# A change to a kernel

A Trainium2 kernel in raw Bass. Each change is traced through the code before it is run; then its result is given, and at the end why.

## The inputs

From the reference program:

~~~python
kernel_name = 'mk_decoder_preln_d2_seqx_r4_f83c89'
~~~

The reference program's inputs, by name, type and shape:

~~~text
x: float32 [16, 256, 256]
ctx_1024: float32 [16, 77, 256]
L0_attn_Wq_w: float32 [256, 256]
L0_attn_Wq_b: float32 [256]
L0_attn_Wk_w: float32 [256, 256]
L0_attn_Wk_b: float32 [256]
L0_attn_Wv_w: float32 [256, 256]
L0_attn_Wv_b: float32 [256]
L0_attn_convq_w: float32 [256, 256, 3]
L0_attn_convq_b: float32 [256]
L0_attn_convk_w: float32 [256, 256, 3]
L0_attn_convk_b: float32 [256]
L0_attn_qproj_w: float32 [256, 512]
L0_attn_qproj_b: float32 [256]
L0_attn_kproj_w: float32 [256, 512]
L0_attn_kproj_b: float32 [256]
L0_attn_tau1_w: float32 [512, 1, 3]
L0_attn_tau1_b: float32 [512]
L0_attn_tau2_w: float32 [16, 512, 1]
L0_attn_tau2_b: float32 [16]
L0_attn_del1_w: float32 [512, 1, 3]
L0_attn_del1_b: float32 [512]
L0_attn_del2_w: float32 [16, 512, 1]
L0_attn_del2_b: float32 [16]
L0_attn_out_w: float32 [256, 256]
L0_attn_out_b: float32 [256]
L0_xattn_Wq: float32 [256, 256]
L0_xattn_bq: float32 [256]
L0_xattn_Wk: float32 [256, 256]
L0_xattn_bk: float32 [256]
L0_xattn_Wv: float32 [256, 256]
L0_xattn_bv: float32 [256]
L0_xattn_Wp: float32 [256, 256]
L0_xattn_bp: float32 [256]
L0_ffn_W_router: float32 [8, 256]
L0_ffn_b_router: float32 [8]
L0_ffn_experts_inter: float32 [8, 256, 1024]
L0_ffn_experts_out: float32 [8, 1024, 256]
L1_attn_Wq: float32 [256, 256]
L1_attn_Wk: float32 [256, 256]
L1_attn_Wv: float32 [256, 256]
L1_attn_Wo: float32 [256, 256]
L1_xattn_w_cq: float32 [256]
L1_xattn_b_cq: float32 []
L1_xattn_w_c: float32 [256]
L1_xattn_b_c: float32 []
L1_xattn_w_q: float32 [256]
L1_xattn_b_q: float32 []
L1_xattn_W_l: float32 [256, 1024]
L1_xattn_b_l: float32 [256]
L1_ffn_gate_query: float32 [16, 256]
L1_ffn_log_temp: float32 []
L1_ffn_w1: float32 [16, 256, 1024]
L1_ffn_b1: float32 [16, 1024]
L1_ffn_w2: float32 [16, 1024, 256]
L1_ffn_b2: float32 [16, 256]
~~~

## The kernel

This version passes the check below. Parts that the changes do not touch are left out, as marked.

~~~python
from contextlib import ExitStack
import numpy as np
import concourse.bass as bass
from concourse import mybir
F32 = mybir.dt.float32
F16 = mybir.dt.float16
BF16 = mybir.dt.bfloat16
U32 = mybir.dt.uint32
ALU = mybir.AluOpType
ACT = mybir.ActivationFunctionType
AX = mybir.AxisListType
P = 128
B, S, D = 16, 256, 256
NT = S // P
TILES = B * NT
# ... lines 16 to 39 left out
class Order:
    def __init__(self, eng, sem):
        self.eng, self.sem, self.n = eng, sem, 0
    def step(self, ins):
        ins.then_inc(self.sem, 1)
        self.n += 1
        return self.n
    def wait(self, n=None):
        n = self.n if n is None else n
        if n:
            self.eng.wait_ge(self.sem, n)
    def restart(self):
        self.wait()
        self.eng.sem_clear(self.sem)
        self.n = 0
# ... lines 55 to 63 left out
        self.before, self.now = before, now
        self.after = None if now is None else now + 1
# ... lines 66 to 71 left out
def in_parities(eng, body, n=B // 2):
    body(0, Turn(0, 1), None, True)
    with eng.Fori(0, n // 2 - 1) as k:
        one, two, three = (eng.snap(k * 2 + m) for m in (1, 2, 3))
        body(1, Turn(one, two), Turn(eng.snap(k * 2), one), True)
        body(0, Turn(two, three), Turn(one, two), True)
    body(1, Turn(n - 1, n), Turn(n - 2, n - 1), False)
    return Turn(n - 1, n)
def stagger(eng, twins, front, half):
    def both(this, after, w_before):
# ... lines 82 to 86 left out
    both(first, second, None)
    with eng.Fori(1, B // 2 - 1) as i:
        this = Turn(i, eng.snap(i + 1))
        both(this, Turn(this.now, eng.snap(i + 2)), Turn(i - 1, i))
    both(last, None, Turn(last.before - 1, last.before))
    half(twins[1], last, None, None, last)
def stagger_ahead(eng, twins, front, half):
    def both(this, after, w_before):
# ... lines 95 to 99 left out
    both(first, second, None)
    with eng.Fori(1, B // 2 - 1) as i:
        this = Turn(i, eng.snap(i + 1))
        both(this, Turn(this.now, eng.snap(i + 2)), Turn(i - 1, i))
    both(last, None, Turn(last.before - 1, last.before))
# ... lines 105 to 108 left out
def split_product(pe, out, left, right, first, last):
    for n, (a, b) in enumerate(((0, 0), (0, 1), (1, 0))):
        mm = pe.matmul(out, left[a], right[b], start=first and n == 0, stop=last and n == 2)
    return mm
def keep_busy(pe, mem, bank, n):
    for _ in range(n):
        pe.matmul(bank.rearrange("p (r c) -> p r c", c=P), mem.ident16[:, :],
                  mem.ident16[:, :].unsqueeze(1).to_broadcast([P, 4, P]), start=True, stop=True)
def tiles(t, n=NT):
    return t.rearrange("p (n w) -> p n w", n=n)
def const_table():
    i = np.arange(P)
    c = {}
    c["ident"] = np.eye(P)
# ... lines 123 to 139 left out
    c["expert_base"] = np.tile(np.arange(E0) * CAP0, (P, TILES))
    c["expert_number"] = np.tile(np.arange(E0), (P, TILES))
    c["count"] = np.tile(i, (P, 1))
# ... lines 143 to 167 left out
def attention_weights(nc, mem, dram):
    with ExitStack() as ctx:
        sig = Signals(nc, ctx)
        raw = ctx.enter_context(nc.sbuf_tensor("fold_raw", [P, WA_COLS], F32))
        mid = ctx.enter_context(nc.sbuf_tensor("fold_mid", [P, 2 * KT * TAPS * D], F32))
        lb = ctx.enter_context(nc.sbuf_tensor("fold_lb", [P, 2 * KT * 3 * P], F32))
        cb = ctx.enter_context(nc.sbuf_tensor("fold_cb", [P, 2 * KT * P], F32))
# ... lines 175 to 180 stand in the diff
            return raw[:, a:z]
        mid_v = mid[:, :].rearrange("p (s h k o) -> p s h k o", s=2, h=KT, k=TAPS)
        lb_v = lb[:, :].rearrange("p (s h v t) -> p s h v t", s=2, h=KT, v=3)
        cb_v = cb[:, :].rearrange("p (s h t) -> p s h t", s=2, h=KT)
        taps = mem.const("taps").rearrange("p (v t) -> p v t", v=3)
# ... lines 186 to 188 left out
        with nc.Block() as block:
            @block.scalar
            def _(act):
                m = 0
                for s, (side, fold, bias) in enumerate(sides):
                    for k in range(TAPS):
                        for jh in range(KT):
                            act.wait_ge(sig["fold_made"], m + 1)
                            act.activation(part(fold[0], jh, k), banks[m % 4][:, 0:D], ACT.Copy
                                           ).then_inc(sig["fold_high"], 1)
# ... lines 199 to 204 stand in the diff
                sp.dma_start(mem.consts[:, :], dram["consts"]).then_inc(sig["small_loaded"], 16)
                sp.dma_start(mem.cols[:, :], dram["cols"]).then_inc(sig["small_loaded"], 16)
                sp.dma_start(mem.bias[:, :], dram["bias"].broadcast_to([P, BIAS_COLS])).then_inc(sig["small_loaded"], 16)
                sp.dma_start(raw[:, WA_COLS // 2:], dram["wa"][:, WA_COLS // 2:]).then_inc(sig["k_loaded"], 16)
# ... lines 209 to 213 left out
            def _(pe):
                n = 0
                for s, (side, fold, bias) in enumerate(sides):
# ... lines 217 to 231 left out
                for s, (side, fold, bias) in enumerate(sides):
# ... lines 233 to 244 left out
                for s, (side, fold, bias) in enumerate(sides):
# ... lines 246 to 252 left out
                                          start=k == 0 and ih == 0, stop=False)
                        for mh in range(KT):
                            mm = pe.matmul(out, cb_v[:, s, mh, :], tail[:, mh, :], start=False, stop=mh == KT - 1)
                        mm.then_inc(sig["bias_made"], 1)
# ... lines 257 to 264 stand in the diff
                    head = tiles(w(side + "_head"), KT)
                    for k in range(TAPS):
                        for ih in range(KT):
                            dve.wait_ge(sig["mid_made"], n + 1)
# ... lines 269 to 285 left out
                for s, (side, fold, bias) in enumerate(sides):
                    for k in range(TAPS):
                        for jh in range(KT):
                            high, low = (part(f, jh, k) for f in fold)
                            dve.wait_ge(sig["fold_high"], m + 1)
# ... lines 291 to 296 stand in the diff
                                for t in range(4):
                                    statistics(4 * (m - FOLDS // 2) + t)
                for t in range(4 * (FOLDS // 2 + 1), TILES):
# ... lines 300 to 319 stand in the diff
                        dve.tensor_tensor(tiles(bias[:, :])[:, t, :], banks[4 + 2 * s + t][:, 0:D],
                                          mem.row("a_" + side), ALU.add)
            @block.gpsimd
            def _(pool):
                pool.wait_ge(sig["small_loaded"], 48)
                pool.tensor_copy(mem.ident16[:, :], mem.const("ident"))
# ... lines 326 to 341 left out
def variance(dve, order, stats, mean, var, tmp):
    st = stats[:, :].rearrange("p (t s) -> p t s", s=6)
    a, b, c = tmp[:3]
    dve.tensor_tensor(a, st[:, :, 1], st[:, :, 4], ALU.add)
    dve.tensor_tensor(b, st[:, :, 1], st[:, :, 4], ALU.subtract)
    order.step(dve.tensor_tensor(c, st[:, :, 2], st[:, :, 5], ALU.add))
    order.wait()
    order.step(dve.tensor_scalar(mean, a, 0.5, None, ALU.mult))
    order.wait()
    order.step(dve.tensor_tensor(a, b, b, ALU.mult))
    order.wait()
# ... lines 353 to 377 stand in the diff
        ins = dve.tensor_scalar(tiles(out)[:, t, :], mem.x[:, bass.ds(b * W2 + t * D, D)],
                                mem.mean[:, col], mem.rstd[:, col], ALU.subtract, ALU.mult)
    return ins
def transpose_entry(pe, mem, out, src):
    for h in range(KT):
        for t in range(NT):
            ins = pe.transpose(out[:, (h * NT + t) * P:(h * NT + t + 1) * P],
                               tiles(src)[:, t, h * P:(h + 1) * P], mem.const("ident"))
    return ins
def residual_add(dve, mem, b, now, ready, update, updated):
# ... lines 388 to 391 left out
    for t in range(NT):
        dve.bn_stats(mem.stats[:, bass.ds((b * NT + t) * 6, 6)], mem.x[:, bass.ds(b * W2 + t * D, D)])
# ... lines 394 to 397 left out
        ins = pe.transpose(o[:, c * P:(c + 1) * P], v[:, t, c, :], mem.ident16[:, :])
    return ins
def first_attention(nc, mem):
    with ExitStack() as ctx:
        sig = Signals(nc, ctx)
        folds = [[t[:, :].rearrange("p (h k o) -> p h k o", h=KT, k=TAPS) for t in parts]
                 for parts in (mem.fold_q, mem.fold_k)]
# ... lines 405 to 416 left out
        for p in range(2):
            def sb(name, cols, dt=F32):
                return ctx.enter_context(nc.sbuf_tensor(f"a_{name}{p}", [P, cols], dt))
# ... lines 420 to 449 left out
        with nc.Block() as block:
            @block.tensor
            def _(pe):
                def bias(out, n):
                    return pe.matmul(out, mem.ones[:, :], mem.bias_parts[:, n * D:(n + 1) * D], start=False, stop=True)
# ... lines 455 to 459 left out
                def project_v(u, i):
                    pe.wait_ge(u["x_parts_ready"], i.now)
                    pe.wait_ge(u["x_updated"], i.before)
                    for t in range(NT):
# ... lines 464 to 467 left out
                        mm = bias(u.high[:, t * D:(t + 1) * D], 0)
# ... lines 469 to 494 left out
                def sum_tau_delta(u, i):
                    pe.wait_ge(u["td_parts_ready"], i.now)
                    for t in range(NT):
                        for s in range(2):
                            mm = pe.matmul(u.low[:, (t * 2 + s) * H:(t * 2 + s + 1) * H],
                                           u.td_parts[:, s * S + t * P:s * S + (t + 1) * P], mem.const("quarters"),
# ... lines 501 to 510 left out
                def rows(u, i, s, before):
# ... lines 512 to 515 left out
                    elif s == 1 and before:
                        pe.wait_ge(other(u)["exp_done"], before.count(8, 8))
                    elif s >= 2:
# ... lines 519 to 530 left out
                def columns_of_scores(u, i, w, j, w_before, c):
# ... lines 532 to 537 left out
                    elif c == 1:
# ... lines 539 to 663 left out
            def _(act):
                def norm(u, i):
                    act.wait_ge(u["td_made"], i.before)
                    for t in range(NT):
                        col = bass.ds((i.before * 2 + u.p) * NT + t, 1)
                        ins = act.activation(tiles(u.xn[:, :])[:, t, :],
                                             mem.x[:, bass.ds((i.before * 2 + u.p) * W2 + t * D, D)], ACT.Identity,
                                             bias=mem.shift[:, col], scale=mem.rstd[:, col])
# ... lines 672 to 693 left out
                def exp_td(u, i):
                    act.wait_ge(u["td_logits"], i.now)
                    act.activation(u.td[:, :], u.td[:, :], ACT.Exp, scale=-1.0).then_inc(u["td_exp"], 1)
# ... lines 697 to 953 left out
def divide_by_sums(dve, u, now, order, o_bank, rec, on, floor=None):
# ... lines 955 to 965 left out
        ins = dve.tensor_tensor(tiles(on[:, :])[:, t, :].rearrange("p (h d) -> p h d", d=DH), o[:, :, 0:DH],
                                r.unsqueeze(2).to_broadcast([P, H, DH]), ALU.mult)
    ins.then_inc(u["on_ready"], 1)
def cross_attention(nc, mem, dram):
    with ExitStack() as ctx:
        sig = Signals(nc, ctx)
# ... lines 972 to 980 left out
        bias_parts, ones = (ctx.enter_context(nc.sbuf_tensor("b_" + n, [P, w], BF16))
                            for n, w in (("bias_parts", 4 * D), ("ones", P)))
        thirds = [ctx.enter_context(nc.sbuf_tensor(f"b_third{k}", [P, 4 * D], BF16)) for k in range(3)]
        left = ctx.enter_context(nc.sbuf_tensor("b_left", [P, 4 * D], F32))
        twins = []
        for p in range(2):
            def sb(name, cols, dt=F32):
                return ctx.enter_context(nc.sbuf_tensor(f"b_{name}{p}", [P, cols], dt))
# ... lines 989 to 1001 left out
        with nc.Block() as block:
# ... lines 1003 to 1010 left out
            def _(pe):
                def bias(out, name, rows=P):
# ... lines 1013 to 1018 left out
                def project_kv(u, i):
# ... lines 1020 to 1024 left out
                    bias(out, "x_kv", CTX).then_inc(u["kv_projected"], 1)
# ... lines 1026 to 1103 left out
            def _(act):
                act.preload_act_table(ACT.Exp)
                def norm(u, i):
                    act.wait_ge(u["xn_transposed"], i.before)
                    for t in range(NT):
                        col = bass.ds(i.before * 2 * NT + (u.p * NT + t), 1)
                        ins = act.activation(tiles(u.xn[:, :])[:, t, :],
                                             mem.x[:, bass.ds(i.before * 2 * W2 + (u.p * W2 + t * D), D)], ACT.Identity,
                                             bias=mem.shift[:, col], scale=mem.rstd[:, col])
# ... lines 1113 to 1200 left out
            def _(dve):
                order = Order(dve, sig["dve_step"])
                def split_bias(a, z):
                    here = mem.const("ident")
                    one, two, three = (t[:, a:z] for t in thirds)
                    rows, rest, parts = bias_rows[:, a:z], left[:, a:z], bias_parts[:, a:z]
                    order.step(dve.tensor_copy(one, rows))
                    order.wait()
                    order.step(dve.tensor_tensor(rest, rows, one, ALU.subtract))
                    order.wait()
                    order.step(dve.tensor_copy(two, rest))
                    order.wait()
                    dve.tensor_tensor(three, rest, two, ALU.subtract)
                    order.step(dve.tensor_scalar(parts, one, here[:, 0:1], None, ALU.mult))
                    for k, third in ((1, two), (2, three)):
                        order.wait()
                        ins = dve.scalar_tensor_tensor(out=parts, in0=third, scalar=here[:, k:k + 1], in1=parts,
                                                       op0=ALU.mult, op1=ALU.add)
                        if k == 1:
                            order.step(ins)
                    ins.then_inc(sig["bias_split"], 1)
# ... lines 1222 to 1261 left out
                def divide(u, i):
# ... lines 1263 to 1267 left out
                    for t in range(NT):
                        ins = dve.tensor_tensor(
                            u.o[:, t * D:(t + 1) * D].rearrange("p (h a d) -> p h a d", h=KT, d=DH),
                            u.weigh_bank[t][:, :, 0:P].rearrange("p h (a d) -> p h a d", d=DH),
                            u.rec_v[:, t, :, 0:8].unsqueeze(3).to_broadcast([P, KT, 8, DH]), ALU.mult)
# ... lines 1273 to 1281 left out
                def statistics(u, i):
                    dve.wait_ge(u["x_added"], i.now)
                    for t in range(NT):
                        at = value(dve, i.before * 2 + u.p) * NT + t
                        dve.bn_stats(mem.stats[:, bass.ds(at * 6, 6)], mem.x[:, bass.ds(at * D, D)])
                def front(w, j, v):
                    split_bias(0, 3 * D)
                    for u in twins:
                        dve.memset(u.v_v[:, :, P:NX], 1.0)
                        dve.tensor_copy(u.kv_v[:, :, NX:NW],
                                        mem.const("head_block")[:, P:NX].unsqueeze(1).to_broadcast([P, KT, 8]))
# ... lines 1293 to 1298 left out
                    split_bias(3 * D, 4 * D)
                    mask(w, j)
                    order.restart()
                def half(u, i, w, j, w_before, v):
# ... lines 1303 to 1318 left out
                    statistics(u, i)
# ... lines 1320 to 1322 left out
def routed_experts(nc, mem, dram):
    with ExitStack() as ctx:
        token = ctx.enter_context(nc.sbuf_tensor("c_token", [P, E0 * CAP0 // P], U32))
        with ExitStack() as early:
            logits = early.enter_context(nc.sbuf_tensor("c_logits", [P, TILES * E0], F32))
# ... lines 1328 to 1332 left out
class EntryLogits:
    R = 4
    def __init__(self, nc, mem, dram, name, xn, ctx, weights, experts, stored):
        def sb(n, cols):
            return ctx.enter_context(nc.sbuf_tensor(f"{name}_{n}", [P, cols], F32))
        self.mem, self.dram, self.experts, self.stored = mem, dram, experts, stored
        self.sig = Signals(nc, ctx)
# ... lines 1340 to 1348 left out
    def tensor(self, pe):
        sig, bank = self.sig, self.mem.banks
# ... lines 1351 to 1367 left out
        def turn_back(g):
# ... lines 1369 to 1371 left out
            for t in range(NT):
                mm = pe.transpose(bank[6 + g % 2][:, t * P:(t + 1) * P], self.by_expert[g % 2][:, t * P:(t + 1) * P],
                                  self.mem.const("ident"))
# ... lines 1375 to 1384 left out
        sig = self.sig
# ... lines 1386 to 1392 left out
        sig, mem, bank = self.sig, self.mem, self.mem.banks
# ... lines 1394 to 1418 left out
def router_logits(nc, mem, dram, xn, logits, stored):
    with ExitStack() as ctx:
        work = EntryLogits(nc, mem, dram, "c", xn, ctx, tiles(mem.w("router"), KT), E0, stored)
        by_entry = logits[:, :].rearrange("q (b t e) -> q b t e", t=NT, e=E0)
        with nc.Block() as block:
# ... lines 1424 to 1433 left out
            def _(dve):
                def finish(g, turned):
                    for t in range(NT):
                        ins = dve.tensor_tensor(by_entry[:, g * work.R:(g + 1) * work.R, t, :], turned[:, :, t, :],
                                                mem.row("router").unsqueeze(1).to_broadcast([P, work.R, E0]), ALU.add)
                    return ins
                work.vector(dve, finish)
def choose_experts(nc, mem, logits, token, stored):
    with ExitStack() as ctx:
        sig = Signals(nc, ctx)
        NE = TILES * E0
        def sb(name, cols):
            return ctx.enter_context(nc.sbuf_tensor("c_" + name, [P, cols], F32))
        w, cand, rest = sb("w", NE), sb("cand", NE), sb("rest", NE)
        sel = [sb(f"sel{k}", NE) for k in range(2)]
# ... lines 1449 to 1455 stand in the diff
        ST = E0 * CAP0 // P
# ... lines 1457 to 1462 stand in the diff
        def wide(t):
            return t[:, :].unsqueeze(2).to_broadcast([P, TILES, E0])
        number, base = mem.const("expert_number"), mem.const("expert_base")
        ap_v = [t[:, :].rearrange("p (t c) -> p t c", c=P) for t in at_place]
        it_v = [t[:, :].rearrange("p (t s c) -> p t s c", s=2, c=ST) for t in in_tile]
        with nc.Block() as block:
            @block.sync
            def _(sp):
                sp.wait_ge(stored, 16 * B)
            @block.scalar
# ... lines 1473 to 1478 stand in the diff
                pe.matmul(bank[0][:, 0:NE], mem.const("before"), chosen[:, :], start=True, stop=True)
                pe.matmul(bank[1][:, 0:NE], mem.const("taps")[:, 0:P], chosen[:, :], start=True,
# ... lines 1481 to 1486 stand in the diff
                mm.then_inc(sig["found"], 1)
            @block.vector
            def _(dve):
                order = Order(dve, sig["dve_step"])
# ... lines 1491 to 1497 stand in the diff
                do(dve.tensor_reduce(red[:, :], v(w), AX.X, ALU.add))
                do(dve.reciprocal(red[:, :], red[:, :]))
                do(dve.tensor_tensor(v(w), v(w), wide(red), ALU.mult))
                src = w
                for k in range(2):
                    do(dve.tensor_reduce(val[k][:, :], v(src), AX.X, ALU.max))
                    do(dve.tensor_tensor(v(cand), v(src), wide(val[k]), ALU.is_equal))
                    do(dve.scalar_tensor_tensor(out=cand[:, :], in0=cand[:, :], scalar=-64.0, in1=number, op0=ALU.mult,
                                                op1=ALU.add))
                    do(dve.tensor_reduce(red[:, :], v(cand), AX.X, ALU.min))
                    do(dve.tensor_tensor(v(sel[k]), v(cand), wide(red), ALU.is_equal))
                    if k == 0:
                        do(dve.scalar_tensor_tensor(out=rest[:, :], in0=sel[0][:, :], scalar=-2.0, in1=w[:, :],
                                                    op0=ALU.mult, op1=ALU.add))
                        src = rest
                do(dve.tensor_tensor(chosen[:, :], sel[0][:, :], sel[1][:, :], ALU.add))
                do(dve.scalar_tensor_tensor(out=chosen[:, :], in0=w[:, :], scalar=0.0, in1=chosen[:, :], op0=ALU.is_gt,
# ... lines 1515 to 1517 left out
                do(dve.tensor_copy(total[:, :], bank[1][:, 0:NE]))
                for e in range(E0):
                    ins = dve.tensor_tensor_scan(v(upto)[:, :, e], mem.const("taps")[:, 0:TILES], v(total)[:, :, e], 0.0,
                                                 ALU.mult, ALU.add)
                do(ins)
                do(dve.tensor_tensor(upto[:, :], upto[:, :], total[:, :], ALU.subtract))
                do(dve.tensor_tensor(pos[:, :], bank[0][:, 0:NE], upto[:, :], ALU.add))
                do(dve.scalar_tensor_tensor(out=keep[:, :], in0=pos[:, :], scalar=float(CAP0), in1=chosen[:, :],
                                            op0=ALU.is_lt, op1=ALU.mult))
                do(dve.tensor_tensor(pos[:, :], pos[:, :], base, ALU.add))
                for k in range(2):
                    do(dve.tensor_tensor(prod[:, :], sel[k][:, :], keep[:, :], ALU.mult))
                    do(dve.tensor_reduce(kept[:, :], v(prod), AX.X, ALU.add))
                    do(dve.tensor_tensor(prod[:, :], prod[:, :], pos[:, :], ALU.mult))
                    do(dve.tensor_reduce(slot[:, :], v(prod), AX.X, ALU.add))
# ... lines 1533 to 1546 stand in the diff
                    do(dve.tensor_scalar(it_v[k][:, :, 1, :], it_v[k][:, :, 0, :], mem.const("partition"), None, ALU.mult))
                    dve.tensor_tensor(it_v[k][:, :, 0, :], it_v[k][:, :, 0, :],
                                      count16[:, 0:TILES].unsqueeze(2).to_broadcast([P, TILES, ST]), ALU.mult
                                      ).then_inc(sig["one_hot"], 1)
                    dve.wait_ge(sig["one_hot"], k + 1)
                dve.wait_ge(sig["found"], 1)
                do(dve.tensor_copy(found[:, :], bank[2][:, 0:2 * ST]))
                do(dve.scalar_tensor_tensor(out=found[:, 0:ST], in0=found[:, 0:ST], scalar=float(P),
# ... lines 1555 to 1562 left out
def expert_blocks(nc, mem, dram, token):
# ... lines 1564 to 1566 left out
    with ExitStack() as ctx:
        sig = Signals(nc, ctx)
        def sb(name, cols, dt=F32):
            return ctx.enter_context(nc.sbuf_tensor("c_" + name, [P, cols], dt))
# ... lines 1571 to 1579 left out
        w1_v, xt_v = ([tiles(t[:, :], KT) for t in parts] for parts in (w1, xt))
        hid_v = [tiles(t[:, :], IT) for t in hid]
        w2_v = [[tiles(t[:, :], IT) for t in parts] for parts in w2]
        with nc.Block() as block:
# ... lines 1584 to 1607 left out
            def _(pe):
                def turn_slots(e, first):
                    pe.wait_ge(sig["gathered"], e.count(16 * CT, 16 * CT))
                    for k, (bk, h, at, n) in enumerate(TURNED):
                        if not first:
                            pe.wait_ge(sig["h_hi"], e.count(NH, k - 3) if k < 3 else e.before * NH)
                        for c in range(n):
                            ct = at + c
                            mm = pe.transpose(bank[bk][:, c * P:(c + 1) * P],
                                              xg[:, ct * D + h * P:ct * D + (h + 1) * P], mem.const("ident"))
# ... lines 1618 to 1647 left out
            def _(act):
                act.preload_act_table(ACT.Relu)
# ... lines 1650 to 1660 left out
                def expert(p, e, more):
                    act.wait_ge(sig["y_made"], e.count(CT, 0))
                    for n in range(NH):
# ... lines 1664 to 1667 left out
                        act.activation(h32[n % 4][:, :], src, ACT.Relu)
                        act.activation(hid_v[0][:, it, c * HALF:(c + 1) * HALF], src, ACT.Relu).then_inc(sig["h_hi"], 1)
# ... lines 1670 to 1736 left out
def linear_attention(nc, mem, dram):
    with ExitStack() as ctx:
        sig = Signals(nc, ctx)
# ... lines 1740 to 1751 left out
        one, eps = (ctx.enter_context(nc.sbuf_tensor("d_" + n, [P, 1], F32)) for n in ("one", "eps"))
        twins = []
        for p in range(2):
            def sb(name, cols, dt=F32):
                return ctx.enter_context(nc.sbuf_tensor(f"d_{name}{p}", [P, cols], dt))
# ... lines 1757 to 1764 left out
            u.stats, u.moments = sb("stats", NT * 6), sb("moments", NT * 2)
# ... lines 1766 to 1785 left out
        with nc.Block() as block:
            @block.tensor
            def _(pe):
# ... lines 1789 to 1843 left out
                def multiply_first(u, i):
# ... lines 1845 to 1848 left out
                    for c in range(4):
                        one, two = (product(u, 0, p, c) for p in range(2))
                    one.then_inc(u["multiplied0"], 1)
# ... lines 1852 to 1951 left out
            def _(act):
                act.preload_act_table_set("natural_log_exp_and_others")
                act.activation(w_half[0], w_in, ACT.Copy).then_inc(sig["w_high_made"], 1)
                def inverse_deviation(u, i):
                    act.wait_ge(u["var_ready"], i.now)
                    act.activation(u.log_var[:, :], u.var, ACT.Ln, bias=eps[:, :]).then_inc(u["log_ready"], 1)
                    act.wait_ge(u["log_ready"], i.now)
                    act.activation(u.rstd[:, :], u.log_var[:, :], ACT.Exp, scale=-0.5).then_inc(u["rstd_ready"], 1)
                def norm(u, i):
                    act.wait_ge(u["norm_ready"], i.now)
                    for t in range(NT):
                        ins = act.activation(tiles(u.xn[:, :])[:, t, :],
                                             mem.x[:, bass.ds((i.before * 2 + u.p) * W2 + t * D, D)], ACT.Identity,
                                             bias=u.shift[:, t:t + 1], scale=u.rstd[:, t:t + 1])
# ... lines 1966 to 1995 left out
                def mask(u, i, s):
# ... lines 1997 to 1999 left out
                    act.activation(prods[s][:, 4 * P:8 * P], u.ring_bank[1], ACT.Relu).then_inc(u["masked1"], 1)
# ... lines 2001 to 2107 left out
            def _(dve):
                order = Order(dve, sig["dve_step"])
                dve.tensor_copy(ident_b[:, :], mem.const("ident"))
# ... lines 2111 to 2130 left out
                def scales(u, i):
# ... lines 2132 to 2140 left out
                    ins.then_inc(u["var_ready"], 1)
                def shift(u, i):
# ... lines 2143 to 2171 left out
                def take_first_keys(u, i):
                    dve.wait_ge(u["kv_made"], i.now)
                    dve.tensor_tensor(u.kv_v, tiles(u.high, KT), mem.const("head_block32").unsqueeze(1)
                                      .to_broadcast([P, KT, 2 * P]), ALU.mult).then_inc(u["kv_ready"], 1)
# ... lines 2176 to 2257 left out
def coattention(nc, mem, dram):
    with ExitStack() as ctx:
        sig = Signals(nc, ctx)
# ... lines 2261 to 2269 left out
        for p in range(2):
            def sb(name, cols, dt=F32):
                return ctx.enter_context(nc.sbuf_tensor(f"e_{name}{p}", [P, cols], dt))
# ... lines 2273 to 2293 left out
        with nc.Block() as block:
# ... lines 2295 to 2396 left out
            def _(act):
                act.preload_act_table(ACT.Exp)
                def norm(q, i, done):
                    for u in twins:
                        act.wait_ge(u["q2c_made"], done)
                        for t in range(NT):
                            col = bass.ds(i.before * 2 * NT + (u.p * NT + t), 1)
                            ins = act.activation(tiles(u.xn[q][:, :])[:, t, :],
                                                 mem.x[:, bass.ds(i.before * 2 * W2 + (u.p * W2 + t * D), D)], ACT.Identity,
                                                 bias=mem.shift[:, col], scale=mem.rstd[:, col])
# ... lines 2407 to 2461 left out
            def _(dve):
# ... lines 2463 to 2486 left out
                def pair(q, i, ago, more):
# ... lines 2488 to 2507 left out
                    for u in twins:
# ... lines 2509 to 2511 left out
                        dve.reciprocal(u.e_sum[0:1, :], u.e_sum[0:1, :]).then_inc(u["e_sum_ready"], 1)
# ... lines 2513 to 2542 left out
GROUPS, EB = 2, B // 2
def sinkhorn_experts(nc, mem, dram, out):
    with ExitStack() as ctx:
        def sb(name, cols, dt=F32, c=ctx):
            return c.enter_context(nc.sbuf_tensor("f_" + name, [P, cols], dt))
# ... lines 2548 to 2558 left out
def gate_logits(nc, mem, dram, xn, out, logits, stored):
    with ExitStack() as ctx:
        sig = Signals(nc, ctx)
# ... lines 2562 to 2564 left out
        with nc.Block() as block:
            @block.sync
            def _(sp):
                work.sync(sp)
                sp.dma_start(out.rearrange("(t p) d -> p t d", p=P), tiles(mem.x[:, :], TILES)).then_inc(stored, 16)
# ... lines 2570 to 2577 left out
            def _(dve):
                def finish(g, turned):
                    if g == 0:
                        dve.wait_ge(sig["temp_ready"], 1)
                        dve.reciprocal(inv_temp[:, :], inv_temp[:, :]).then_inc(sig["inv_temp_ready"], 1)
# ... lines 2583 to 2586 left out
def sinkhorn(nc, mem, logits, affinity):
    STEPS, N = 6, EB * NT
    with ExitStack() as ctx:
        sig = Signals(nc, ctx)
        def sb(name, cols):
            return [ctx.enter_context(nc.sbuf_tensor(f"f_{name}{g}", [P, cols], F32)) for g in range(GROUPS)]
# ... lines 2593 to 2675 left out
def choose_tokens(nc, mem, affinity, rows, gates, stored):
    with ExitStack() as ctx:
        sig = Signals(nc, ctx)
        def sb(name, cols, dt=F32):
            return ctx.enter_context(nc.sbuf_tensor("f_" + name, [P, cols], dt))
        best, where = sb("best", GROUPS * CAP1), sb("where", GROUPS * CAP1, U32)
        token, left = sb("token", GROUPS * CAP1), sb("left", GROUPS * S)
        bank = mem.banks
        with nc.Block() as block:
# ... lines 2685 to 2688 left out
            def _(pe):
                pe.wait_ge(sig["best_ready"], 1)
                pe.transpose(bank[1][:, 0:P], best[:, :], mem.const("ident")).then_inc(sig["gates_made"], 1)
                pe.wait_ge(sig["token_ready"], 1)
                pe.transpose(bank[2][:, 0:P], token[:, :], mem.const("ident")).then_inc(sig["rows_made"], 1)
# ... lines 2694 to 2723 left out
def gated_experts(nc, mem, dram, out, rows, gates):
# ... lines 2725 to 2727 left out
    with ExitStack() as ctx:
        sig = Signals(nc, ctx)
        def sb(name, cols, dt=F32):
            return ctx.enter_context(nc.sbuf_tensor("f_" + name, [P, cols], dt))
# ... lines 2732 to 2745 left out
        with nc.Block() as block:
# ... lines 2747 to 2802 left out
            def _(act):
# ... lines 2804 to 2816 left out
                def expert(p, e, more):
                    act.wait_ge(sig["y_made"], e.count(CT, 0))
                    act.wait_ge(sig["w1_loaded"], e.count(32, 32))
                    for n in range(NH):
                        it, c = divmod(n, 2)
                        src, bias = bank[2 * c + it % 2], b1[p][:, it:it + 1]
                        act.wait_ge(sig["h_made"], e.count(NH, n + 1))
                        act.wait_ge(sig["h_lo"], e.count(NH, max(n - 3, 0)))
                        act.activation(h32[n % 4][:, :], src, ACT.Gelu_apprx_tanh, bias=bias).then_inc(sig["h_full"], 1)
                        act.activation(hid_v[0][:, it, c * HALF:(c + 1) * HALF], src, ACT.Gelu_apprx_tanh, bias=bias
# ... lines 2827 to 2924 left out
class Memory:
    def __init__(self, nc, ctx):
        def sb(name, cols, dt=F32):
            return ctx.enter_context(nc.sbuf_tensor(name, [P, cols], dt))
        self.x = sb("x", TILES * D)
        self.stats = sb("stats", TILES * 6)
        self.mean, self.rstd, self.shift = (sb(n, TILES) for n in ("mean", "rstd", "shift"))
        self.consts = sb("consts", CONST_COLS)
        self.cols = sb("cols", COL_COLS)
        self.bias = sb("bias", BIAS_COLS)
        self.wb = sb("wb", WB_COLS)
        self.ident16 = sb("ident16", P, F16)
        self.sig = Signals(nc, ctx)
# ... lines 2938 to 2940 left out
    def attention(self, nc, ctx):
        def sb(name, cols, dt=F32):
            return ctx.enter_context(nc.sbuf_tensor(name, [P, cols], dt))
# ... lines 2944 to 2947 left out
        self.bias_parts, self.ones = sb("bias_parts", 2 * D, BF16), sb("ones", P, BF16)
        self.x_pad = [sb(f"x_pad{p}", KT * (S + 2)) for p in range(2)]
    def stacks(self, nc, ctx):
        def sb(name, cols, dt=F32):
            return ctx.enter_context(nc.sbuf_tensor(name, [P, cols], dt))
        self.slot = [sb(f"slot{k}", TILES, U32) for k in range(2)]
        self.choice_weight = [sb(f"choice_weight{k}", TILES) for k in range(2)]
# ... lines 2955 to 2957 left out
    def const(self, name):
        a, z = CONST_AT[name]
        return self.consts[:, a:z]
    def row(self, name):
        a, z = BIAS_AT[name]
        return self.bias[:, a:z]
# ... lines 2964 to 2966 left out
def decoder(nc, dram, out):
    with ExitStack() as ctx:
        mem = Memory(nc, ctx)
        dram["slots_out"] = nc.dram_tensor("slots_out", (E0 * CAP0, D), F32).ap()
        dram["tokens"] = nc.dram_tensor("tokens", (B * S, D), F32).ap()
        with ExitStack() as stacks:
            mem.stacks(nc, stacks)
            with ExitStack() as attn:
# ... lines 2975 to 2981 stand in the diff
            cross_attention(nc, mem, dram)
            clear_signals(nc)
            norm_scales(nc, mem, "c")
# ... lines 2985 to 2988 left out
        norm_scales(nc, mem, "e")
        coattention(nc, mem, dram)
        clear_signals(nc)
        norm_scales(nc, mem, "f")
# ... lines 2993 to 2996 left out
def packed(order, parts):
    out = np.concatenate([parts[n] for n in order], 1)
    return np.ascontiguousarray(out, np.float32)
def lay_out(i):
# ... lines 3001 to 3038 left out
    return {
        "x": i["x"].reshape(TILES, P, D).transpose(1, 0, 2).reshape(P, TILES * D),
        "wa": packed(WA_AT, wa), "wb": packed(WB_AT, wb), "consts": packed(CONST_AT, CONSTS),
        "cols": packed(COL_AT, cols),
        "bias": packed(BIAS_AT, {k: v.reshape(1, -1) for k, v in rows.items()}),
# ... lines 3044 to 3063 left out
~~~

## The check

Each version is built for the chip and then run in the instruction-level simulator with its race detector on. The run must end, and the outputs must be finite and agree with the reference within bounds. A version can fail by a data race, a semaphore race, a deadlock, NaN or inf, wrong values, a read of memory that it has not written, or a refusal by the build. The simulator fills memory that was never written with NaN and refuses most reads of bytes that still belong to an earlier tile.

## Change 1, to the kernel above

~~~diff
--- before.py
+++ after.py
@@ -175,6 +175,7 @@
         thirds = [ctx.enter_context(nc.sbuf_tensor(f"fold_third{k}", [P, 2 * D], BF16)) for k in range(3)]
         left = ctx.enter_context(nc.sbuf_tensor("fold_left", [P, 2 * D], F32))
         banks = mem.banks
+        tmp = [ctx.enter_context(nc.sbuf_tensor(f"fold_tmp{k}", [P, TILES], F32)) for k in range(4)]
         first = WB_AT["x_q"][0]
         def w(name):
             a, z = WA_AT[name]
@@ -199,6 +200,7 @@
                             m += 1
                 act.wait_ge(sig["wb_loaded"], 16)
                 act.activation(mem.w_v[0][:, :], mem.w("a_v"), ACT.Copy).then_inc(sig["w_v_high"], 1)
+                standard_deviation(act, sig, tmp)
             @block.sync
             def _(sp):
                 sp.dma_start(raw[:, 0:WA_COLS // 2], dram["wa"][:, 0:WA_COLS // 2]).then_inc(sig["q_loaded"], 16)
@@ -257,8 +259,25 @@
             @block.vector
             def _(dve):
                 FOLDS = 2 * TAPS * KT
+                order = Order(dve, sig["dve_step"])
+                both, parts, here = mem.bias[:, 0:2 * D], mem.bias_parts[:, :], mem.const("ident")
                 def statistics(t):
                     dve.bn_stats(mem.stats[:, t * 6:(t + 1) * 6], mem.x[:, t * D:(t + 1) * D])
+                def split_bias(n):
+                    if n == 0:
+                        ins = dve.tensor_copy(thirds[0][:, :], both)
+                    elif n == 1:
+                        ins = dve.tensor_tensor(left[:, :], both, thirds[0][:, :], ALU.subtract)
+                    elif n == 2:
+                        ins = dve.tensor_copy(thirds[1][:, :], left[:, :])
+                    elif n == 3:
+                        dve.tensor_tensor(thirds[2][:, :], left[:, :], thirds[1][:, :], ALU.subtract)
+                        ins = dve.tensor_scalar(parts, thirds[0][:, :], here[:, 0:1], None, ALU.mult)
+                    else:
+                        ins = dve.scalar_tensor_tensor(out=parts, in0=thirds[n - 3][:, :], scalar=here[:, n - 3:n - 2],
+                                                       in1=parts, op0=ALU.mult, op1=ALU.add)
+                    order.step(ins)
+                    order.wait()
                 n = 0
                 for s, (side, fold, bias) in enumerate(sides):
                     dve.wait_ge(sig[side + "_loaded"], 16)
@@ -291,6 +310,8 @@
                             dve.tensor_tensor(low, banks[m % 4][:, 0:D], high, ALU.subtract
                                               ).then_inc(sig["fold_copied"], 1)
                             m += 1
+                            if m <= 6:
+                                split_bias(m - 1)
                             if m == FOLDS // 2:
                                 dve.wait_ge(sig["x_loaded"], 16)
                             if m >= FOLDS // 2:
@@ -300,20 +321,7 @@
                     statistics(t)
                 dve.wait_ge(sig["w_v_high"], 1)
                 dve.tensor_tensor(mem.w_v[1][:, :], mem.w("a_v"), mem.w_v[0][:, :], ALU.subtract)
-                order = Order(dve, sig["dve_step"])
-                both, parts, here = mem.bias[:, 0:2 * D], mem.bias_parts[:, :], mem.const("ident")
-                order.step(dve.tensor_copy(thirds[0][:, :], both))
-                order.wait()
-                order.step(dve.tensor_tensor(left[:, :], both, thirds[0][:, :], ALU.subtract))
-                order.wait()
-                order.step(dve.tensor_copy(thirds[1][:, :], left[:, :]))
-                order.wait()
-                dve.tensor_tensor(thirds[2][:, :], left[:, :], thirds[1][:, :], ALU.subtract)
-                order.step(dve.tensor_scalar(parts, thirds[0][:, :], here[:, 0:1], None, ALU.mult))
-                for k in (1, 2):
-                    order.wait()
-                    order.step(dve.scalar_tensor_tensor(out=parts, in0=thirds[k][:, :], scalar=here[:, k:k + 1],
-                                                        in1=parts, op0=ALU.mult, op1=ALU.add))
+                mean_scales(dve, order, sig, mem, tmp)
                 for s, (side, fold, bias) in enumerate(sides):
                     for t in range(NT):
                         dve.wait_ge(sig["bias_made"], 2 * s + t + 1)
@@ -353,25 +361,28 @@
     order.step(dve.tensor_scalar(a, a, 0.25, LN_EPS, ALU.mult, ALU.add))
     order.wait()
     return dve.scalar_tensor_tensor(out=var, in0=c, scalar=1.0 / D, in1=a, op0=ALU.mult, op1=ALU.add)
+def mean_scales(dve, order, sig, mem, tmp):
+    a, b, c, std = (t[:, :] for t in tmp)
+    variance(dve, order, mem.stats, mem.mean[:, :], b, (a, b, c)).then_inc(sig["var_ready"], 1)
+    dve.wait_ge(sig["std_ready"], 1)
+    order.step(dve.reciprocal(mem.rstd[:, :], std))
+    order.wait()
+    dve.scalar_tensor_tensor(out=mem.shift[:, :], in0=mem.mean[:, :], scalar=-1.0, in1=mem.rstd[:, :],
+                             op0=ALU.mult, op1=ALU.mult)
+def standard_deviation(act, sig, tmp):
+    act.wait_ge(sig["var_ready"], 1)
+    act.activation(tmp[3][:, :], tmp[1][:, :], ACT.Sqrt).then_inc(sig["std_ready"], 1)
 def norm_scales(nc, mem, name):
     with ExitStack() as ctx:
         sig = Signals(nc, ctx)
-        tmp = ctx.enter_context(nc.sbuf_tensor(name + "_ln_tmp", [P, 4 * TILES], F32))
-        a, b, c, std = (tmp[:, i * TILES:(i + 1) * TILES] for i in range(4))
+        tmp = [ctx.enter_context(nc.sbuf_tensor(f"{name}_ln_tmp{k}", [P, TILES], F32)) for k in range(4)]
         with nc.Block() as block:
             @block.vector
             def _(dve):
-                order = Order(dve, sig["ln_step"])
-                variance(dve, order, mem.stats, mem.mean[:, :], b, (a, b, c)).then_inc(sig["var_ready"], 1)
-                dve.wait_ge(sig["std_ready"], 1)
-                order.step(dve.reciprocal(mem.rstd[:, :], std))
-                order.wait()
-                dve.scalar_tensor_tensor(out=mem.shift[:, :], in0=mem.mean[:, :], scalar=-1.0, in1=mem.rstd[:, :],
-                                         op0=ALU.mult, op1=ALU.mult)
+                mean_scales(dve, Order(dve, sig["ln_step"]), sig, mem, tmp)
             @block.scalar
             def _(act):
-                act.wait_ge(sig["var_ready"], 1)
-                act.activation(std, b, ACT.Sqrt).then_inc(sig["std_ready"], 1)
+                standard_deviation(act, sig, tmp)
 def normalize(dve, mem, b, out):
     for t in range(NT):
         col = bass.ds(b * NT + t, 1)
@@ -1449,7 +1460,7 @@
         chosen, total, upto, pos, keep, prod = (sb(n, NE) for n in ("chosen", "total", "upto", "pos", "keep", "prod"))
         red = sb("red", TILES)
         val = [sb(f"val{k}", TILES) for k in range(2)]
-        kept, slot, tile = (sb(n, TILES) for n in ("kept", "slot", "tile"))
+        kept, slot, tile, place = (sb(n, TILES) for n in ("kept", "slot", "tile", "place32"))
         place16, tile16 = (ctx.enter_context(nc.sbuf_tensor("c_" + n, [P, TILES], F16)) for n in ("place", "tile16"))
         count16 = ctx.enter_context(nc.sbuf_tensor("c_count", [P, P], F16))
         ints = ctx.enter_context(nc.sbuf_tensor("c_ints", [P, TILES], U32))
@@ -1457,6 +1468,7 @@
         at_place = [ctx.enter_context(nc.sbuf_tensor(f"c_at_place{k}", [P, TILES * P], F16)) for k in range(2)]
         in_tile = [ctx.enter_context(nc.sbuf_tensor(f"c_in_tile{k}", [P, TILES * 2 * ST], F16)) for k in range(2)]
         found = sb("found", 2 * ST)
+        neg_place, one = sb("neg_place", TILES), sb("one", 1)
         bank = mem.banks
         def v(t):
             return t[:, :].rearrange("p (t e) -> p t e", e=E0)
@@ -1473,6 +1485,14 @@
             def _(act):
                 act.wait_ge(sig["shifted"], 1)
                 act.activation(w[:, :], w[:, :], ACT.Exp).then_inc(sig["exp_done"], 1)
+                act.wait_ge(sig["count_ready"], 1)
+                act.wait_ge(sig["place_ready"], 1)
+                for t in range(TILES):
+                    ins = act.activation(ap_v[0][:, t, :], count16[:, :], ACT.Square, bias=neg_place[:, t:t + 1])
+                ins.then_inc(sig["squared"], 1)
+                act.wait_ge(sig["squared"], 1)
+                act.activation(at_place[0][:, :], at_place[0][:, :], ACT.Relu, bias=one[:, :], scale=-1.0
+                               ).then_inc(sig["first_places"], 1)
             @block.tensor
             def _(pe):
                 pe.wait_ge(sig["chosen_ready"], 1)
@@ -1481,6 +1501,8 @@
                           stop=True).then_inc(sig["counted"], 1)
                 for k in range(2):
                     pe.wait_ge(sig["one_hot"], k + 1)
+                    if k == 0:
+                        pe.wait_ge(sig["first_places"], 1)
                     for t in range(TILES):
                         mm = pe.matmul(bank[2][:, 0:2 * ST], ap_v[k][:, t, :], it_v[k][:, t, :, :],
                                        start=k == 0 and t == 0, stop=k == 1 and t == TILES - 1)
@@ -1491,7 +1513,8 @@
                 def do(ins):
                     order.step(ins)
                     order.wait()
-                dve.tensor_copy(count16[:, :], mem.const("count"))
+                dve.memset(one[:, :], 1.0)
+                dve.tensor_copy(count16[:, :], mem.const("count")).then_inc(sig["count_ready"], 1)
                 do(dve.tensor_reduce(red[:, :], v(logits), AX.X, ALU.max))
                 dve.tensor_tensor(v(w), v(logits), wide(red), ALU.subtract).then_inc(sig["shifted"], 1)
                 dve.wait_ge(sig["exp_done"], 1)
@@ -1533,14 +1556,20 @@
                     do(dve.tensor_tensor(mem.choice_weight[k][:, :], val[k][:, :], kept[:, :], ALU.mult))
                     do(dve.tensor_copy(mem.slot[k][:, :], slot[:, :]))
                     do(dve.tensor_scalar(ints[:, :], mem.slot[k][:, :], 127, None, ALU.bitwise_and))
-                    do(dve.tensor_copy(place16[:, :], ints[:, :]))
+                    if k == 0:
+                        do(dve.tensor_copy(place[:, :], ints[:, :]))
+                        dve.tensor_scalar(neg_place[:, :], place[:, :], -1.0, None, ALU.mult
+                                          ).then_inc(sig["place_ready"], 1)
+                    else:
+                        do(dve.tensor_copy(place16[:, :], ints[:, :]))
                     do(dve.tensor_scalar(ints[:, :], mem.slot[k][:, :], 7, None, ALU.logical_shift_right))
                     do(dve.tensor_copy(tile[:, :], ints[:, :]))
                     do(dve.scalar_tensor_tensor(out=tile[:, :], in0=tile[:, :], scalar=1.0, in1=kept[:, :], op0=ALU.add,
                                                 op1=ALU.mult))
                     do(dve.tensor_scalar(tile16[:, :], tile[:, :], -1.0, None, ALU.add))
-                    dve.tensor_tensor(ap_v[k], count16[:, :].unsqueeze(1).to_broadcast([P, TILES, P]),
-                                      place16[:, :].unsqueeze(2).to_broadcast([P, TILES, P]), ALU.is_equal)
+                    if k == 1:
+                        dve.tensor_tensor(ap_v[k], count16[:, :].unsqueeze(1).to_broadcast([P, TILES, P]),
+                                          place16[:, :].unsqueeze(2).to_broadcast([P, TILES, P]), ALU.is_equal)
                     do(dve.tensor_tensor(it_v[k][:, :, 0, :],
                                          count16[:, 0:ST].unsqueeze(1).to_broadcast([P, TILES, ST]),
                                          tile16[:, :].unsqueeze(2).to_broadcast([P, TILES, ST]), ALU.is_equal))
@@ -2975,7 +3004,6 @@
                 mem.attention(nc, attn)
                 attention_weights(nc, mem, dram)
                 clear_signals(nc)
-                norm_scales(nc, mem, "a")
                 first_attention(nc, mem)
             clear_signals(nc)
             norm_scales(nc, mem, "b")
~~~

### Trace

1. Hunks in order.
 - `attention_weights`: four new SBUF tensors `fold_tmp0..3`, [128, TILES] F32, with TILES = 16*2 = 32, so 128 bytes per partition each.
 - ACT block: `standard_deviation(act, sig, tmp)` appended after the `w_v_high` activation.
 - DVE block: `order`, `both`, `parts`, `here` moved to the front; `split_bias(n)` defined.
 - DVE fold loop: `if m <= 6: split_bias(m - 1)`.
 - DVE tail: the old split removed; `mean_scales(dve, order, sig, mem, tmp)` added.
 - `norm_scales` refactored into `mean_scales` and `standard_deviation`, with four separate tensors.
 - `choose_experts`: new `place32`, `neg_place`, `one`; ACT builds `at_place[0]` by Square and Relu; PE waits `first_places`; DVE signals `count_ready`, `place_ready`.
 - `decoder`: `norm_scales(nc, mem, "a")` removed.

2. `split_bias` reads `mem.bias[:, 0:2*D]` and `mem.const("ident")`. Who orders those loads before m = 1? The SP lines load consts, cols and bias, each `.then_inc(sig["small_loaded"], 16)`, total 48. In the old code the split stood after the whole fold loop, and the later add reads `mem.row("a_" + side)`. In the new code, the first split comes after the first fold subtract: `dve.wait_ge(sig["fold_high"], m + 1)`. `fold_high` follows ACT, which waits `fold_made`, from PE. DVE's own `mid_made` loop needs only the weights and PE's transforms. PE's bias product uses `lb_v`/`cb_v`, whose makers are in left-out lines; `taps = mem.const("taps")` is defined at the head of this function and is the evident source for them, so some engine must wait for `small_loaded` before that product can exist. Left-out lines 269 to 285 on DVE hold that wait. One semaphore shared by three DMAs in flight together can be tested safely only at 48, as `pool.wait_ge(sig["small_loaded"], 48)` does, and 48 covers bias too. The Pool cast of `ident` is a separate consumer. The wait on the DVE side is not printed; the dependency through `taps` makes an earlier 48 likely.

3. Split order for m = 1..6. n = 0 writes `thirds[0]`; n = 1 writes `left` from it; n = 2 writes `thirds[1]`; n = 3 writes `thirds[2]` and `parts`; n = 4 uses `thirds[1]`, column 1; n = 5 uses `thirds[2]`, column 2. In n = 3 the subtraction is not stepped but the following `tensor_scalar` is. `thirds[2]` is read at n = 5, two waits later. The old code had the same unstepped subtract ahead of a stepped scale; a DVE queue is strict FIFO, and the completion of the later instruction on that engine stands after the earlier one. FOLDS = 2*TAPS*KT; KT = 2, and `taps` has three views, so TAPS is 3 and FOLDS 12: m reaches 6. At m = 6, `m == FOLDS // 2` waits x and statistics start with t = 0..3. The last call, m = 12, has 4*6+3 = 27; the tail loop covers 4*7 = 28 to 31. All 32 statistics are issued.

4. `mem.stats` to `variance` in the same block. `bn_stats` calls carry no increment. Before, the Block end and `clear_signals` separated them from `norm_scales`. Now `mean_scales` runs on the same DVE queue: the statistics, then `dve.wait_ge(sig["w_v_high"], 1)`, then `dve.tensor_tensor(mem.w_v[1]...)`, then `variance`, whose first instruction `dve.tensor_tensor(a, st[:, :, 1], st[:, :, 4], ALU.add)` reads all stats. Does anything wait for the last `bn_stats`? The wait on `w_v_high` is an ACT event, needing only `wb_loaded` and ACT's own progress, so it says nothing about DVE. The last `order.wait()` was at m = 6, before the statistics. The Trainium skill says the drain does not make a same-engine read-after-write safe without a semaphore, although one intervening DVE instruction removes the stale read measured there. The `w_v[1]` subtract is exactly such an intervening instruction after stats column 31. Statistics 28..30 are further back.

5. Does the kernel elsewhere rely on a one-instruction gap? In `variance`, `dve.tensor_tensor(a,...)`, `b`, then a stepped `c`, with a wait before `a` is read: three instructions and still a wait. `split_bias` in cross_attention waits likewise, and `do()` waits after every dependent instruction. In `mean_scales` itself, `order.step(dve.reciprocal(...))` then `order.wait()`. In choose_experts, `for e in range(E0)` scans share one step, again with a wait before their read. So the printed code carries a semaphore on these same-engine DVE dependencies: the race detector is treated as needing one. The stats-to-variance path has none. The gap instruction helps only the silicon timing, not an ordering by semaphore.

6. Could a wait in the path give transitive order? After statistics t = 31 the only waits are `w_v_high` (ACT) and then variance's first read. ACT's `w_v_high` increment depends on `wb_loaded` and the folds up to m = 12 by way of PE and DVE counts, none of which follow t = 28..31. No order.

7. The rest of `mean_scales`: var write increments `var_ready`; `variance(...)` returns unstepped `scalar_tensor_tensor`, so only one increment rides on it. ACT waits `var_ready` 1, reads `tmp[1]` (b), writes `tmp[3]`. DVE waits `std_ready`, reads `std`. `b` as `var` and as scratch is as before. No deadlock: ACT has no later obligation to DVE. DVE's final `bias` add waits `bias_made` from PE, independent. `shift` and `rstd` are read by `first_attention` after the Block ends.

8. `choose_experts` ACT. Square of count16 plus neg_place: (i - place)^2, at most 127^2 = 16129, fits F16; zero only on equality; Relu(1 - x) gives 1 or 0. Rounding keeps nonzero values at least 1. `one` is written by a memset without increment, but the following `tensor_copy` increments `count_ready`, which ACT waits for; a later FIFO instruction's completion covers it. `neg_place` increments `place_ready`; ACT waits. The earlier `do` on `place` orders its read. Squares: `squared` rides on the last of 32, then ACT waits. PE waits `first_places` before k = 0 products. DVE in k = 1 writes `ap_v[1]`, a different tensor; `place` and `neg_place` are not rewritten. PE for k = 0 waits `one_hot` 1 and `first_places`; no cycle, since ACT needs only DVE's earlier work.

9. Space: 512 bytes plus small tensors; growth is small. Removing `norm_scales("a")` moves all its writes into the fold Block; `clear_signals` remains between.

10. Forecast: the faults rank with the stats read first. `dve.bn_stats` for t = 28..31 and `variance`'s first add touch the same `mem.stats` bytes in one Block with no DVE semaphore between them, on every schedule. The bias load order at m = 1 is the lesser open point. A data race is expected.

Verdict before the run: it fails with a data race (chance of passing: 22 in 100).

### Result

The version failed with a data race.

~~~text
RaceCondition: Single-core race (core 0)
READ(stats) without proper synchronization with prior op WRITE(stats) which is DVE instruction #44, but this READ is only synchronized with DVE instructions through #43.
Prior Instruction I-268 : DVE BNStats out=[dt.float32@stats_set+48:[[192, 128], [1, 6]]] in=[dt.float32@x_set+2048:[[8192, 128], [1, 256]]] 
Current Instruction I-302 : DVE TensorTensor out=[dt.float32@fold_tmp0_set:[[32, 128], [1, 32]]] in=[dt.float32@stats_set+1:[[192, 128], [6, 32]], dt.float32@stats_set+4:[[192, 128], [6, 32]]] op=AluOpType.add 
~~~

## Trying a fix

Step 4 found this: DVE #44, I-268, writes `stats` at +48, which is tile 8 (8 * 6). I-302, the first add of `variance` in `mean_scales`, is synchronized only through #43. One step on the `w_v[1]` subtract, then a wait, covers all earlier statistics.

~~~diff
--- before.py
+++ after.py
@@ -321,5 +321,6 @@
                     statistics(t)
                 dve.wait_ge(sig["w_v_high"], 1)
-                dve.tensor_tensor(mem.w_v[1][:, :], mem.w("a_v"), mem.w_v[0][:, :], ALU.subtract)
+                order.step(dve.tensor_tensor(mem.w_v[1][:, :], mem.w("a_v"), mem.w_v[0][:, :], ALU.subtract))
+                order.wait()
                 mean_scales(dve, order, sig, mem, tmp)
                 for s, (side, fold, bias) in enumerate(sides):
~~~

The subtract follows every `bn_stats` on the in-order DVE queue, so its counted completion orders all 32 writes before `variance` reads them. It adds one increment to `dve_step`, which `Order` counts itself, and the wait needs no other engine, so no cycle arises. No memory is added. The remaining risk is a second fault in `choose_experts`, which runs later; its printed handshakes look complete. Chance of passing: 86 in 100.

The patched version passed the check.

The pass confirms that one counted completion behind the statistics, waited for before `variance`, supplies the missing order; the patched version was not run on a chip. It cures the fault. The wait also holds `variance` until the `w_v[1]` subtract has completed, more than `stats` alone needs. A step on the `bn_stats` of t = 31 would serve too, with `statistics` returning its instruction. Nothing of the change is undone.

## Why change 1 failed

Rule, from the message: a DVE read needs synchronization with an earlier DVE write; queue position alone is not counted. Before the change, the end of the Block and `clear_signals(nc)` stood between the statistics and the `variance` of `norm_scales`.

Harm on a chip is unclear: the Trainium skill's VectorE page says the drain does not make a same-engine read safe, yet one intervening DVE instruction removed the staleness measured there, and the `w_v[1]` subtract intervenes.

The trace in hindsight. Steps 4 to 6 decided it. Step 4: "it says nothing about DVE" is false: ACT reaches `w_v_high` after its folds, which depend on DVE, as step 6 then says. Step 10 names t = 28 to 31; those are unordered too, but the reported one is t = 8, and by the message all from 8 on lack order. Step 2's bias wait rested on left-out lines, and step 3's TAPS = 3 was inferred; t = 8 fits it. The patched version, with both unchanged, settles the bias doubt and bears out step 8 for the check.

To carry over. When a phase is merged into its producer's Block, the Block end no longer orders them: find the semaphore that covers the producer's last write, even when both run on DVE.
